# A change to a kernel

A Trainium2 kernel in raw Bass. Each change is traced through the code before it is run; then its result is given, and at the end why.

## The inputs

From the reference program:

~~~python
kernel_name = 'mk_gnn_preln_d2_gnn_r64_4edf25'
~~~

The reference program's inputs, by name, type and shape:

~~~text
x: float32 [100000, 64]
src: int32 [25000]
dst: int32 [25000]
edge_attr_32: float32 [25000, 32]
L0_gnn_W: float32 [64, 128]
L0_gnn_b: float32 [64]
L1_gnn_msg_w1: float32 [2, 96, 64]
L1_gnn_msg_b1: float32 [2, 64]
L1_gnn_msg_w2: float32 [2, 64, 64]
L1_gnn_msg_b2: float32 [2, 64]
L1_gnn_upd_w1: float32 [128, 64]
L1_gnn_upd_b1: float32 [64]
L1_gnn_upd_w2: float32 [64, 64]
L1_gnn_upd_b2: float32 [64]
~~~

## The kernel

This version passes the check below. Parts that the changes do not touch are left out, as marked.

~~~python
import concourse.bass as bass
from concourse import mybir
from collections import namedtuple
from contextlib import ExitStack
FP32 = mybir.dt.float32
I32 = mybir.dt.int32
BF16 = mybir.dt.bfloat16
ALU = mybir.AluOpType
ACT = mybir.ActivationFunctionType
AX = mybir.AxisListType
def gnn_program(nc, x, src, dst, edge_attr, gnn_w, gnn_b, msg_w1, msg_b1, msg_w2, msg_b2,
                upd_w1, upd_b1, upd_w2, upd_b2, out):
    N, D = x.shape
    E = src.shape[0]
    DE = edge_attr.shape[1]
    P = 128
    G = 16
    CHUNK = P * G
    NFULL = N // CHUNK
    STEPS = NFULL + 1
    PREST = (N - NFULL * CHUNK) // G
    assert PREST * G + NFULL * CHUNK == N
    Q = 4
    T = STEPS * Q
    assert (T - Q) * P < E <= T * P
    EPAD = T * P
    TF = E // P
    EREST = E - TF * P
    H = T // 2
    UNROLL = 4
    assert STEPS % UNROLL == 1
    GD = G * D
    QD = Q * D
    NBLK = GD // P
    R1 = D + 1
    EPS = 1e-5
    SENT = 1 << 17
    x1_d = nc.dram_tensor("x1_scratch", (N + EPAD, D), FP32, kind="Internal").ap()
    agg_d = nc.dram_tensor("agg_scratch", (N + EPAD, D), FP32, kind="Internal").ap()
    ctx = ExitStack()
    with ctx:
        def sb(name, shape, dt=FP32):
            return ctx.enter_context(nc.sbuf_tensor(name, shape, dt))
        def pb(name, cols):
            return ctx.enter_context(nc.psum_tensor(name, [P, cols], FP32))
        def sem(name):
            return ctx.enter_context(nc.semaphore(name))
        def sems(name, n):
            return [sem(f"{name}{k}") for k in range(n)]
        ident = sb("ident", [P, P])
        zeros = sb("zeros", [P, GD])
        ones = sb("ones", [1, P])
# ... lines 53 to 65 left out
        u1_bd = sb("u1_bd", [P, P])
        u2_bd = sb("u2_bd", [P, P])
        w1h = sb("w1h", [P, 2, P])
        w1e = sb("w1e", [P, Q, P])
# ... lines 70 to 72 left out
        w2u = sb("w2u", [P, D])
        b2c = sb("b2c", [D, 2])
        b2sum = sb("b2sum", [D, P])
        b2u = sb("b2u", [1, Q, D])
        b1c = sb("b1c", [P, 1])
        ub1c = sb("ub1c", [P, 1])
# ... lines 79 to 89 left out
        xin = [sb(f"xin{k}", [P, GD]) for k in range(UNROLL)]
        agg = [sb(f"agg{k}", [P, GD]) for k in range(2)]
        xc = [sb(f"xc{k}", [P, GD]) for k in range(2)]
        sq = sb("sq", [P, GD])
        h = [sb(f"h{k}", [P, GD]) for k in range(2)]
        hT = [sb(f"hT{k}", [P, GD]) for k in range(2)]
        xce = [sb(f"xce{k}", [P, QD]) for k in range(2)]
        sqe = sb("sqe", [P, QD])
        he = [sb(f"he{k}", [P, QD]) for k in range(2)]
        hTe = [sb(f"hTe{k}", [P, QD]) for k in range(2)]
        stats = sb("stats", [P, 3, G + Q])
        stat = stats[:, :, 0:G]
        state = stats[:, :, G:G + Q]
        eps = sb("eps", [P, 1])
        cols = [sb(f"cols{k}", [P, Q, 2]) for k in range(2)]
        same = [sb(f"same{k}", [P, Q, 2, P]) for k in range(2)]
        msg = [sb(f"msg{k}", [P, Q, R1]) for k in range(2)]
        run = [sb(f"run{k}", [P, Q, R1]) for k in range(2)]
        rdeg = sb("rdeg", [P, 2 * Q])
        ea = [sb(f"ea{k}", [P, Q * DE]) for k in range(UNROLL)]
        eaT = [sb(f"eaT{k}", [P, P]) for k in range(2)]
        hid = [sb(f"hid{k}", [P, Q * P]) for k in range(2)]
        psD = pb("psD", 512)
        psT = [pb(f"psT{k}", 512) for k in range(2)]
        psY = pb("psY", 1024)
        psE = pb("psE", 512)
        psR = pb("psR", 512)
        psH = pb("psH", 512)
        def wait(eng, s, value):
            if not isinstance(value, int) or value > 0:
                eng.wait_ge(s, value)
        def real(i):
            return not isinstance(i, int) or 0 <= i < STEPS
        def steps(eng, body, peel=2):
            turns = STEPS // UNROLL
            for u in range(UNROLL):
                body(u, 0, u)
            with eng.Fori(1, turns + 1 - peel) as k:
                for u in range(UNROLL):
                    body(k * UNROLL + u, k, u)
            for k in range(turns + 1 - peel, turns):
                for u in range(UNROLL):
                    body(k * UNROLL + u, k, u)
            body(STEPS - 1, turns, 0)
        FILLED_ROWS = 3
        psP = [psD, psH]
        w_loaded = sem("w_loaded")
# ... lines 137 to 156 left out
        a_stored = sems("a_stored", UNROLL)
        a_scat = sems("a_scat", UNROLL)
        b_x = sems("b_x", UNROLL)
        b_agg = sems("b_agg", 2)
        b_gath = sems("b_gath", UNROLL)
        b_ea = sems("b_ea", UNROLL)
        b_scat = sems("b_scat", UNROLL)
        b_stored = sems("b_stored", UNROLL)
        def stage(prefix, names):
            return namedtuple(prefix, names)(*(sem(f"{prefix}_{n}") for n in names))
        LN = ["sum", "xc", "sq", "ss", "std", "rstd", "h"]
        SEG = ["cols", "dstb", "same", "msg", "run_pe", "run", "deg", "rdeg", "rows"]
        ad = stage("ad", LN + ["tr0", "tr1", "hT0", "hT1", "y0", "y1", "x1_0", "x1"])
        ae = stage("ae", LN + SEG + ["tr", "hT", "w"])
        bd = stage("bd", LN + ["tr0", "tr1", "hT0", "hT1", "p0", "p1", "r0", "r1", "y0", "y1", "out"])
        be = stage("be", LN + SEG + ["tr", "hT", "eatr", "eaT", "hid_pe", "hid", "w"])
        fills = [(zeros, 0.0), (w_raw, 0.0), (u1_bd, 0.0), (u2_bd, 0.0), (w1h, 0.0), (w1e, 0.0), (ones, 1.0), (eps, EPS), (ones3, 1.0)]
        FILLED_ALL = FILLED_ROWS + len(fills)
        RUN_FILLED = 3
        W_DMAS = 2 * (2 + 2 + 2 + 2) + 2 * Q + 3
        SPARE_DMAS = -(-(EPAD // P) // G)
        block = ctx.enter_context(nc.Block())
        def node_chunk(t, i):
            return t[bass.ds(i * CHUNK, CHUNK), :].rearrange("(p g) d -> p (g d)", p=P)
        def node_rest(t):
            return t[NFULL * CHUNK:N, :].rearrange("(p g) d -> p (g d)", p=PREST)
        @block.sync
        def _(sp):
# ... lines 185 to 205 left out
            for a in range(2):
                lo = a * D
                for half in range(2):
                    sp.dma_start(w_raw[lo:lo + D, half, lo:lo + D], gnn_w[:, half * D:(half + 1) * D]
                                 ).then_inc(w_loaded, 16)
                sp.dma_start(u1_bd[lo:lo + D, lo:lo + D], upd_w1[0:D, :]).then_inc(w_loaded, 16)
                sp.dma_start(u2_bd[lo:lo + D, lo:lo + D], upd_w2[:, :]).then_inc(w_loaded, 16)
                for layer in range(2):
                    sp.dma_start(w1h[lo:lo + D, a, layer * D:(layer + 1) * D], msg_w1[layer, 0:D, :]
                                 ).then_inc(w_loaded, 16)
                sp.dma_start(ub1c[lo:lo + D, :], upd_b1.rearrange("(f o) -> f o", o=1)).then_inc(w_loaded, 16)
                sp.dma_start(b2c[:, a:a + 1], msg_b2[a, :].rearrange("(f o) -> f o", o=1)
                             ).then_inc(w_loaded, 16)
# ... lines 219 to 223 left out
            sp.dma_start(u1b[:, :], upd_w1[D:2 * D, :]).then_inc(w_loaded, 16)
            sp.dma_start(b1c[:, :], msg_b1.rearrange("l (f o) -> (l f) o", o=1)).then_inc(w_loaded, 16)
            def load_x(t, i, k, u, landed):
                if isinstance(i, int) and i == STEPS - 1:
                    sp.dma_start(xin[u][0:PREST, :], node_rest(t)).then_inc(landed[u], 16)
                else:
                    sp.dma_start(xin[u][:, :], node_chunk(t, i)).then_inc(landed[u], 16)
            def store_x(t, i, u, stored):
                if isinstance(i, int) and i == STEPS - 1:
                    sp.dma_start(node_rest(t), xin[u][0:PREST, :]).then_inc(stored[u], 16)
                else:
                    sp.dma_start(node_chunk(t, i), xin[u][:, :]).then_inc(stored[u], 16)
            load_x(x, 0, 0, 0, a_x)
            load_x(x, 1, 0, 1, a_x)
            load_x(x, 2, 0, 2, a_x)
# ... lines 239 to 244 left out
            def step_a(i, k, u):
                v = (u + 3) % UNROLL
                kv = k + (u + 3) // UNROLL
                if real(i - 1):
                    sp.wait_ge(a_stored[v], kv * 16)
                    sp.sem_inc(x1_landed, 1)
                if real(i + 3):
                    load_x(x, i + 3, kv, v, a_x)
                if isinstance(i, int) and i == STEPS - 1:
                    sp.dma_start(node_rest(agg_d), zeros[0:PREST, :]).then_inc(agg_zeroed, 16)
                else:
                    sp.dma_start(node_chunk(agg_d, i), zeros[:, :]).then_inc(agg_zeroed, 16)
                sp.wait_ge(ad.x1, i + 1)
                store_x(x1_d, i, u, a_stored)
            steps(sp, step_a)
            sp.wait_ge(a_stored[(STEPS - 1) % UNROLL], 16 * ((STEPS - 1) // UNROLL + 1))
            sp.sem_inc(x1_landed, 1)
            for u in range(UNROLL):
                sp.wait_ge(a_scat[u], 16 * Q * ((STEPS - 1 - u) // UNROLL + 1))
            def step_ea(i, k, u):
                wait(sp, be.eatr, i - UNROLL + 1)
                if isinstance(i, int) and i == STEPS - 1:
                    e0 = i * Q * P
                    nf = TF - i * Q
                    sp.dma_start(ea[u][:, 0:nf * DE].rearrange("p (q c) -> p q c", c=DE),
                                 edge_attr[e0:e0 + nf * P, :].rearrange("(q p) c -> p q c", p=P)
                                 ).then_inc(b_ea[u], 16)
                    sp.dma_start(ea[u][0:EREST, nf * DE:(nf + 1) * DE], edge_attr[e0 + nf * P:E, :]
                                 ).then_inc(b_ea[u], 16)
                else:
                    sp.dma_start(ea[u][:, :].rearrange("p (q c) -> p q c", c=DE),
                                 edge_attr[bass.ds(i * (Q * P), Q * P), :].rearrange("(q p) c -> p q c", p=P)
                                 ).then_inc(b_ea[u], 16)
            steps(sp, step_ea)
            def load_agg(i, s):
                sp.wait_ge(agg_landed, sp.value_load(need[0:1, 1, bass.ds(i, 1)], min_val=1, max_val=STEPS))
                if isinstance(i, int) and i == STEPS - 1:
                    sp.dma_start(agg[s][0:PREST, :], node_rest(agg_d)).then_inc(b_agg[s], 16)
                else:
                    sp.dma_start(agg[s][:, :], node_chunk(agg_d, i)).then_inc(b_agg[s], 16)
            load_x(x1_d, 0, 0, 0, b_x)
            load_agg(0, 0)
            load_x(x1_d, 1, 0, 1, b_x)
            load_x(x1_d, 2, 0, 2, b_x)
            def step_b(i, k, u):
                v = (u + 3) % UNROLL
                kv = k + (u + 3) // UNROLL
                wait(sp, b_stored[v], kv * 16)
                if real(i + 3):
                    load_x(x1_d, i + 3, kv, v, b_x)
                if not (isinstance(i, int) and i + 1 >= STEPS):
                    wait(sp, bd.p1, i)
                    load_agg(i + 1 if not isinstance(i, int) or i + 1 < NFULL else STEPS - 1, (u + 1) % 2)
                sp.wait_ge(bd.out, i + 1)
                store_x(out, i, u, b_stored)
            steps(sp, step_b)
            for u in range(UNROLL):
                sp.wait_ge(b_stored[u], 16 * ((STEPS - 1 - u) // UNROLL + 1))
        def norm_sum(dve, s, i, xv, st):
            wait(dve, s.xc, i)
            nc.vector.tensor_reduce(st[:, 0, :], xv, AX.X, ALU.add).then_inc(s.sum, 1)
        def norm_center(dve, s, i, xv, st, centered):
            n = xv.shape[1]
            wait(dve, s.h, i - 1)
            dve.wait_ge(s.sum, i + 1)
            nc.vector.scalar_tensor_tensor(out=centered[:, :].rearrange("p (g d) -> p g d", d=D),
                                           in0=st[:, 0, :].unsqueeze(2).to_broadcast([P, n, D]), scalar=-1.0 / D,
                                           in1=xv, op0=ALU.mult, op1=ALU.add).then_inc(s.xc, 1)
        def norm_square(act, s, i, centered, squared):
            act.wait_ge(s.xc, i + 1)
            wait(act, s.ss, i)
            nc.scalar.activation(squared[:, :], centered[:, :], ACT.Square, scale=D ** -0.5).then_inc(s.sq, 1)
        def norm_var(dve, s, i, squared, st):
            dve.wait_ge(s.sq, i + 1)
            nc.vector.tensor_reduce(st[:, 1, :], squared[:, :].rearrange("p (g d) -> p g d", d=D), AX.X,
                                    ALU.add).then_inc(s.ss, 1)
        def norm_std(act, s, i, st):
            act.wait_ge(s.ss, i + 1)
            nc.scalar.activation(st[:, 1, :], st[:, 1, :], ACT.Sqrt, bias=eps[:, 0:1]).then_inc(s.std, 1)
        def norm_rstd(dve, s, i, st):
            dve.wait_ge(s.std, i + 1)
            nc.vector.reciprocal(st[:, 2, :], st[:, 1, :]).then_inc(s.rstd, 1)
        def norm_relu(dve, s, i, centered, st, to, done=None):
            n = st.shape[2]
            dve.wait_ge(s.rstd, i + 1)
            nc.vector.scalar_tensor_tensor(out=to[:, :].rearrange("p (g d) -> p g d", d=D),
                                           in0=centered[:, :].rearrange("p (g d) -> p g d", d=D), scalar=0.0,
                                           in1=st[:, 2, :].unsqueeze(2).to_broadcast([P, n, D]),
                                           op0=ALU.max, op1=ALU.mult).then_inc(done or s.h, 1)
        def transposes(to, of, n, done):
            for j in range(n):
                last = nc.tensor.transpose(to[:, j * P:(j + 1) * P], of[:, j * P:(j + 1) * P], ident[:, :])
            last.then_inc(done, 1)
        def dst_columns(i, b):
            return nc.vector.tensor_copy(cols[b][:, :, :], dst_pair[:, bass.ds(i * Q, Q), :])
        def dst_rows(pe, s, i, b):
            pe.wait_ge(s.cols, i + 1)
            wait(pe, s.same, i)
            for q in range(Q):
                last = nc.tensor.transpose(psD[:, q * P:(q + 1) * P], cols[b][:, q, 0:1].to_broadcast([P, P]),
                                           ident[:, :])
            last.then_inc(s.dstb, 1)
        def dst_compare(dve, s, i, b):
            dve.wait_ge(s.dstb, i + 1)
            wait(dve, s.run_pe, Q * (i - 1))
            nc.vector.tensor_tensor(
                same[b][:, :, :, :],
                psD[:, :].rearrange("p (q o e) -> p q o e", q=Q, o=1).to_broadcast([P, Q, 2, P]),
                cols[b][:, :, :].unsqueeze(3).to_broadcast([P, Q, 2, P]), ALU.is_equal).then_inc(s.same, 1)
        def dst_sums(pe, s, i, b, tiles=range(Q)):
            pe.wait_ge(s.same, i + 1)
            pe.wait_ge(s.msg, i + 1)
            for q in tiles:
                to = psR[:, q * R1:(q + 1) * R1]
                before = run[b][:, q - 1, :] if q else run[1 - b][:, Q - 1, :]
                wait(pe, s.run, i * Q + q)
                nc.tensor.matmul(to, same[b][:, q, 0, :], msg[b][:, q, :], start=True, stop=False)
                nc.tensor.matmul(to, same[b][:, q, 1, :], before, start=False, stop=True).then_inc(s.run_pe, 1)
        def dst_sums_out(act, s, i, b, tiles):
            wait(act, s.rows, i - 1)
            for q in tiles:
                act.wait_ge(s.run_pe, i * Q + q + 1)
                nc.scalar.copy(run[b][:, q, :], psR[:, q * R1:(q + 1) * R1]).then_inc(s.run, 1)
        def dst_rows_out(dve, s, i, b, op, by):
            dve.wait_ge(s.run, (i + 1) * Q)
            nc.vector.tensor_scalar(rdeg[:, 0:Q], run[b][:, :, D], by, None, op).then_inc(s.deg, 1)
            dve.wait_ge(s.deg, i + 1)
            nc.vector.reciprocal(rdeg[:, Q:2 * Q], rdeg[:, 0:Q]).then_inc(s.rdeg, 1)
            dve.wait_ge(s.rdeg, i + 1)
            nc.vector.tensor_tensor(edge_rows[:, bass.ds(i * QD, QD)].rearrange("p (q d) -> p q d", d=D),
                                    run[b][:, :, 0:D], rdeg[:, Q:2 * Q].unsqueeze(2).to_broadcast([P, Q, D]),
                                    ALU.mult).then_inc(s.rows, 1)
# ... lines 377 to 387 left out
            def gather(table, j, landed):
                wait(pool, landed[j % UNROLL], 16 * Q * (j // UNROLL))
                for t in range(j * Q, (j + 1) * Q):
                    nc.gpsimd.indirect_dma_start(
                        out=edge_rows[:, t * D:(t + 1) * D], out_offset=None, in_=table,
                        in_offset=bass.IndirectOffsetOnAxis(ap=src_idx[:, t:t + 1], axis=0)
                    ).then_inc(landed[j % UNROLL], 16)
            def scatter(table, j, landed, op):
                wait(pool, landed[j % UNROLL], 16 * Q * (j // UNROLL))
                for t in range(j * Q, (j + 1) * Q):
                    nc.gpsimd.indirect_dma_start(
                        out=table, out_offset=bass.IndirectOffsetOnAxis(ap=end_idx[:, t:t + 1], axis=0),
                        in_=edge_rows[:, t * D:(t + 1) * D], in_offset=None, compute_op=op
                    ).then_inc(landed[j % UNROLL], 16)
# ... lines 402 to 428 left out
        def _(dve):
# ... lines 430 to 485 left out
            dve.wait_ge(need_ready, 7)
            nc.vector.tensor_reduce(need_f[:, 1, :], less[:, :, :], AX.X, ALU.add).then_inc(need_ready, 1)
            dve.wait_ge(need_ready, 8)
            nc.vector.tensor_scalar(need[:, :, :], need_f[:, :, :], 1.0, None, ALU.max).then_inc(need_ready, 1)
            dve.wait_ge(w_loaded, 16 * W_DMAS)
            nc.vector.tensor_tensor(b2sum[:, :], b2c[:, 0:1].to_broadcast([D, P]), b2c[:, 1:2].to_broadcast([D, P]),
                                    ALU.add).then_inc(w_prep, 1)
            dve.wait_ge(w_pe, 1)
            nc.vector.tensor_copy(w_bd[:, :, :], psT[0][:, 0:2 * P].rearrange("p (a c) -> p a c", a=2)
                                  ).then_inc(w_prep, 1)
            nc.vector.tensor_copy(w2t[:, :], psT[1][0:D, 0:P]).then_inc(w_prep, 1)
            dve.wait_ge(w_pe, 2)
            nc.vector.tensor_copy(w2u[:, :], psY[:, 0:D]).then_inc(w_prep, 1)
            nc.vector.tensor_copy(b2u[:, :, :], psY[0:1, D:2 * D].unsqueeze(1).to_broadcast([1, Q, D])
                                  ).then_inc(w_prep, 1)
            def edge_view(i):
                return edge_rows[:, bass.ds(i * QD, QD)].rearrange("p (q d) -> p q d", d=D)
            def node_view(u):
                return xin[u][:, :].rearrange("p (g d) -> p g d", d=D)
            def sums_a(i, k, u):
                if real(i):
                    dve.wait_ge(a_x[u], 16 * (k + 1))
                    norm_sum(dve, ad, i, node_view(u), stat)
                    dve.wait_ge(a_gath[u], 16 * Q * (k + 1))
                    norm_sum(dve, ae, i, edge_view(i), state)
            def center_a(i, u):
                if real(i):
                    norm_center(dve, ad, i, node_view(u), stat, xc[u % 2])
                    norm_center(dve, ae, i, edge_view(i), state, xce[u % 2])
            def columns(s, i, b):
                if real(i):
                    dst_columns(i, b).then_inc(s.cols, 1)
            columns(ae, 0, 0)
            sums_a(0, 0, 0)
            center_a(0, 0)
            sums_a(1, 0, 1)
            def step_a(i, k, u):
# ... lines 523 to 528 left out
                norm_rstd(dve, ae, i, stats)
                wait(dve, ad.tr1, i - 1)
                norm_relu(dve, ae, i, xc[b], stat, h[b], ad.h)
                wait(dve, ae.tr, i - 1)
                norm_relu(dve, ae, i, xce[b], state, he[b])
                sums_a(i + 2, k + (u + 2) // UNROLL, (u + 2) % UNROLL)
# ... lines 535 to 538 left out
            dst_rows_out(dve, ae, STEPS - 1, 0, ALU.max, 1.0)
            def sums_be(i, k, u):
                if real(i):
                    dve.wait_ge(b_gath[u], 16 * Q * (k + 1))
                    norm_sum(dve, be, i, edge_view(i), state)
            def center_be(i, b):
                if real(i):
                    norm_center(dve, be, i, edge_view(i), state, xce[b])
            columns(be, 0, 0)
            sums_be(0, 0, 0)
            center_be(0, 0)
            sums_be(1, 0, 1)
            def step_be(i, k, u):
                b = u % 2
                norm_var(dve, be, i, sqe, state)
                center_be(i + 1, 1 - b)
                norm_rstd(dve, be, i, state)
                dst_compare(dve, be, i, b)
                columns(be, i + 1, 1 - b)
                wait(dve, be.tr, i - 1)
                norm_relu(dve, be, i, xce[b], state, he[b])
                sums_be(i + 2, k + (u + 2) // UNROLL, (u + 2) % UNROLL)
                if real(i - 2):
                    dst_rows_out(dve, be, i - 2, b, ALU.add, 1e-8)
            steps(dve, step_be)
            dst_rows_out(dve, be, STEPS - 2, 1, ALU.add, 1e-8)
            dst_rows_out(dve, be, STEPS - 1, 0, ALU.add, 1e-8)
            def sums_bd(i, k, u):
                if real(i):
                    dve.wait_ge(b_x[u], 16 * (k + 1))
                    norm_sum(dve, bd, i, node_view(u), stat)
            def center_bd(i, u):
                if real(i):
                    norm_center(dve, bd, i, node_view(u), stat, xc[u % 2])
            def finish_bd(i, u):
                if real(i):
                    dve.wait_ge(bd.y1, i + 1)
                    nc.vector.tensor_tensor(xin[u][:, :], psY[:, :], xin[u][:, :], ALU.add).then_inc(bd.out, 1)
            sums_bd(0, 0, 0)
            center_bd(0, 0)
            sums_bd(1, 0, 1)
            def step_bd(i, k, u):
                norm_var(dve, bd, i, sq, stat)
                center_bd(i + 1, (u + 1) % UNROLL)
                norm_rstd(dve, bd, i, stat)
                wait(dve, bd.tr1, i - 1)
                norm_relu(dve, bd, i, xc[u % 2], stat, h[u % 2])
                sums_bd(i + 2, k + (u + 2) // UNROLL, (u + 2) % UNROLL)
                finish_bd(i - 1, (u - 1) % UNROLL)
            steps(dve, step_bd)
            finish_bd(STEPS - 1, 0)
        @block.scalar
        def _(act):
            def node_square(s, i, b):
                if real(i):
                    norm_square(act, s, i, xc[b], sq)
            def edge_square(s, i, b):
                if real(i):
                    norm_square(act, s, i, xce[b], sqe)
            def transposed_out(s, i, b, half):
                act.wait_ge((s.tr0, s.tr1)[half], i + 1)
                nc.scalar.copy(hT[b][:, half * 512:(half + 1) * 512], psT[half][:, :]
                               ).then_inc((s.hT0, s.hT1)[half], 1)
            def x1_out(i, u, half):
                if real(i):
                    act.wait_ge((ad.y0, ad.y1)[half], i + 1)
                    nc.scalar.copy(xin[u][:, half * 512:(half + 1) * 512], psY[:, half * 512:(half + 1) * 512]
                                   ).then_inc((ad.x1_0, ad.x1)[half], 1)
            def msg_a(i, b):
                act.wait_ge(ae.w, i + 1)
                wait(act, ae.run_pe, Q * (i - 1))
                if isinstance(i, int) and i < 2:
                    act.wait_ge(run_filled, RUN_FILLED)
                nc.scalar.copy(msg[b][:, :, 0:D], psH[:, 0:QD].rearrange("p (q d) -> p q d", d=D)
                               ).then_inc(ae.msg, 1)
            node_square(ad, 0, 0)
            edge_square(ae, 0, 0)
            def step_a(i, k, u):
# ... lines 617 to 621 left out
                if real(i - 1):
# ... lines 623 to 625 left out
                    x1_out(i - 1, (u - 1) % UNROLL, 1)
                wait(act, ad.y1, i - 1)
                transposed_out(ad, i, b, 0)
                act.wait_ge(ae.tr, i + 1)
                wait(act, ae.w, i - 1)
                nc.scalar.copy(hTe[b][:, :], psE[:, 0:QD]).then_inc(ae.hT, 1)
                transposed_out(ad, i, b, 1)
                msg_a(i, b)
            steps(act, step_a)
            dst_sums_out(act, ae, STEPS - 1, 0, range(Q))
            for half in range(2):
                x1_out(STEPS - 1, 0, half)
            edge_square(be, 0, 0)
            def step_be(i, k, u):
                b = u % 2
                norm_std(act, be, i, state)
                edge_square(be, i + 1, 1 - b)
                if real(i - 1):
                    dst_sums_out(act, be, i - 1, 1 - b, range(Q))
                act.wait_ge(be.eatr, i + 1)
                wait(act, be.hid_pe, i - 1)
                nc.scalar.copy(hTe[b][:, :], psE[:, 0:QD]).then_inc(be.hT, 1)
                nc.scalar.copy(eaT[b][:, :], psE[:, QD:QD + P]).then_inc(be.eaT, 1)
                act.wait_ge(be.hid_pe, i + 1)
                wait(act, be.w, i - 1)
                nc.scalar.activation(hid[b][:, :], psH[:, :], ACT.Relu, bias=b1c[:, 0:1]).then_inc(be.hid, 1)
                act.wait_ge(be.w, i + 1)
                wait(act, be.run_pe, Q * (i - 1))
                nc.scalar.copy(msg[b][:, :, 0:D], psY[:, 0:QD].rearrange("p (q d) -> p q d", d=D)
                               ).then_inc(be.msg, 1)
            steps(act, step_be)
            dst_sums_out(act, be, STEPS - 1, 0, range(Q))
            node_square(bd, 0, 0)
            def step_bd(i, k, u):
                b = u % 2
                norm_std(act, bd, i, stat)
                node_square(bd, i + 1, 1 - b)
                wait(act, bd.p1, i - 1)
                for half in range(2):
                    transposed_out(bd, i, b, half)
                for half in range(2):
                    act.wait_ge((bd.p0, bd.p1)[half], i + 1)
                    wait(act, (bd.y0, bd.y1)[half], i)
                    nc.scalar.activation(hid[half][:, :], psP[half][:, :], ACT.Relu, bias=ub1c[:, 0:1]
                                         ).then_inc((bd.r0, bd.r1)[half], 1)
            steps(act, step_bd)
        @block.tensor
        def _(pe):
            pe.wait_ge(pool_const, 6)
            for k, to in enumerate((psH, psE, psR)):
                pe.wait_ge(rows_conv, k + 1)
                for a in range(2):
                    last = nc.tensor.transpose(to[:, a * H:(a + 1) * H], rows_f[k][:, a * P:(a + 1) * P],
                                               ident[0:H, 0:H])
                last.then_inc(idxT, 1)
            pe.wait_ge(w_loaded, 16 * W_DMAS)
            for half in range(2):
                nc.tensor.transpose(psT[0][:, half * P:(half + 1) * P], w_raw[:, half, :], ident[:, :])
            nc.tensor.transpose(psT[1][0:D, 0:P], w2[:, :], ident[:, :]).then_inc(w_pe, 1)
            pe.wait_ge(w_prep, 3)
            nc.tensor.matmul(psY[:, 0:D], w2t[:, :], u1b[:, :], start=True, stop=True)
            nc.tensor.matmul(psY[:, D:2 * D], b2sum[:, :], u1b[:, :], start=True, stop=True).then_inc(w_pe, 1)
            pe.wait_ge(w_prep, 5)
            pe.wait_ge(idx_ready, 2)
            def norm_transposes(s, i, b):
                pe.wait_ge(s.h, i + 1)
                for half in range(2):
                    wait(pe, (s.hT0, s.hT1)[half], i)
                    transposes(psT[half], h[b][:, half * 512:(half + 1) * 512], 4, (s.tr0, s.tr1)[half])
            def by_nodes(s, i, half, source, weights, bias, ready, done, read, add=None):
                to = psY[:, half * 512:(half + 1) * 512]
                wait(pe, read, i)
                nc.tensor.matmul(to, ones3[:, :], bias3[:, bias, :], start=True, stop=False)
                if add is not None:
                    nc.tensor.matmul(to, ident[:, :], add[:, half * 512:(half + 1) * 512], start=False, stop=False)
                pe.wait_ge(ready, i + 1)
                for j in range(4):
                    last = nc.tensor.matmul(to[:, j * P:(j + 1) * P], source[:, j * P:(j + 1) * P], weights,
                                            start=False, stop=j == 3)
                last.then_inc(done, 1)
            pe.wait_ge(bias_moved, 16 * 6)
            dst_rows(pe, ae, 0, 0)
            def step_a(i, k, u):
                b = u % 2
                norm_transposes(ad, i, b)
                pe.wait_ge(ae.h, i + 1)
                wait(pe, ae.hT, i)
                transposes(psE[:, 0:QD], he[b], 2, ae.tr)
                if real(i + 1):
                    dst_rows(pe, ae, i + 1, 1 - b)
                pe.wait_ge(ae.hT, i + 1)
                wait(pe, ae.msg, i)
                for j in range(2):
                    last = nc.tensor.matmul(psH[:, j * P:(j + 1) * P], hTe[b][:, j * P:(j + 1) * P],
                                            w_bd[:, 1, :], start=True, stop=True)
                last.then_inc(ae.w, 1)
                for half in range(2):
                    by_nodes(ad, i, half, hT[b][:, half * 512:(half + 1) * 512], w_bd[:, 0, :], 0,
                             (ad.hT0, ad.hT1)[half], (ad.y0, ad.y1)[half], (ad.x1_0, ad.x1)[half], xin[u])
                    dst_sums(pe, ae, i, b, range(2 * half, 2 * half + 2))
            steps(pe, step_a)
            dst_rows(pe, be, 0, 0)
            def step_be(i, k, u):
                b = u % 2
                pe.wait_ge(be.h, i + 1)
                wait(pe, be.eaT, i)
                transposes(psE[:, 0:QD], he[b], 2, be.tr)
                pe.wait_ge(b_ea[u], 16 * (k + 1) if not (isinstance(i, int) and i == STEPS - 1) else 16 * (k + 2))
                transposes(psE[:, QD:QD + P], ea[u], 1, be.eatr)
                if real(i + 1):
                    dst_rows(pe, be, i + 1, 1 - b)
                pe.wait_ge(be.hT, i + 1)
                wait(pe, be.hid, i)
                for a in range(2):
                    nc.tensor.matmul(psH[:, a * QD:(a + 1) * QD], w1h[:, a, :], hTe[b][:, :], start=a == 0,
                                     stop=False)
                pe.wait_ge(be.eaT, i + 1)
                for q in range(Q):
                    at = ((q % 2) * 2 + q // 2) * P
                    last = nc.tensor.matmul(psH[:, at:at + P], w1e[:, q, :], eaT[b][:, :], start=False,
                                            stop=q == Q - 1)
                last.then_inc(be.hid_pe, 1)
                wait(pe, be.msg, i)
                nc.tensor.matmul(psY[:, 0:QD], ones[0:1, :], b2u[0:1, :, :], start=True, stop=False)
                pe.wait_ge(be.hid, i + 1)
                for q in range(Q):
                    at = ((q % 2) * 2 + q // 2) * P
                    last = nc.tensor.matmul(psY[:, q * D:(q + 1) * D], hid[b][:, at:at + P], w2u[:, :],
                                            start=False, stop=q == Q - 1)
                last.then_inc(be.w, 1)
                dst_sums(pe, be, i, b)
            steps(pe, step_be)
            def step_bd(i, k, u):
                b = u % 2
                norm_transposes(bd, i, b)
                pe.wait_ge(b_agg[b], 16 * (k * 2 + u // 2 + 1))
                for half in range(2):
                    pe.wait_ge((bd.hT0, bd.hT1)[half], i + 1)
                    wait(pe, (bd.r0, bd.r1)[half], i)
                    nc.tensor.matmul(psP[half][:, :], u1_bd[:, :], hT[b][:, half * 512:(half + 1) * 512],
                                     start=True, stop=False)
                    for j in range(4):
                        at = half * 512 + j * P
                        last = nc.tensor.matmul(psP[half][:, j * P:(j + 1) * P], agg[b][:, at:at + P],
                                                ident[:, :], start=False, stop=j == 3)
                    last.then_inc((bd.p0, bd.p1)[half], 1)
                for half in range(2):
                    by_nodes(bd, i, half, hid[half], u2_bd[:, :], 1, (bd.r0, bd.r1)[half],
                             (bd.y0, bd.y1)[half], bd.out)
            steps(pe, step_bd)
_INS = ['x', 'src', 'dst', 'edge_attr_32', 'L0_gnn_W', 'L0_gnn_b', 'L1_gnn_msg_w1', 'L1_gnn_msg_b1',
        'L1_gnn_msg_w2', 'L1_gnn_msg_b2', 'L1_gnn_upd_w1', 'L1_gnn_upd_b1', 'L1_gnn_upd_w2', 'L1_gnn_upd_b2']
def kernel(**inputs):
    import numpy as _np
    import concourse.bacc as _bacc
    from concourse import mybir as _mybir
    from concourse.bass_utils import run_bass_kernel_spmd as _run
    nc = _bacc.Bacc("TRN2", target_bir_lowering=False, num_devices=1)
    arrays, args = {}, []
    for name in _INS:
        a = _np.ascontiguousarray(inputs[name])
        arrays[f"in_{name}"] = a
        args.append(nc.dram_tensor(f"in_{name}", a.shape, _mybir.dt.from_np(a.dtype), kind="ExternalInput").ap())
    shape = inputs['x'].shape
    args.append(nc.dram_tensor("out", shape, _mybir.dt.float32, kind="ExternalOutput").ap())
    gnn_program(nc, *args)
    r = _run(nc, [arrays], core_ids=[0])
    return r.results[0]["out"]
~~~

## The check

Each version is built for the chip and then run in the instruction-level simulator with its race detector on. The run must end, and the outputs must be finite and agree with the reference within bounds. A version can fail by a data race, a semaphore race, a deadlock, NaN or inf, wrong values, a read of memory that it has not written, or a refusal by the build. The simulator fills memory that was never written with NaN and refuses most reads of bytes that still belong to an earlier tile.

## Change 1, to the kernel above

~~~diff
--- before.py
+++ after.py
@@ -108,6 +108,7 @@
         rdeg = sb("rdeg", [P, 2 * Q])
         ea = [sb(f"ea{k}", [P, Q * DE]) for k in range(UNROLL)]
         eaT = [sb(f"eaT{k}", [P, P]) for k in range(2)]
+        res = [sb(f"res{k}", [P, GD]) for k in range(2)]
         hid = [sb(f"hid{k}", [P, Q * P]) for k in range(2)]
         psD = pb("psD", 512)
         psT = [pb(f"psT{k}", 512) for k in range(2)]
@@ -120,8 +121,10 @@
                 eng.wait_ge(s, value)
         def real(i):
             return not isinstance(i, int) or 0 <= i < STEPS
-        def steps(eng, body, peel=2):
+        def steps(eng, body, peel=2, lead=0, lag=0):
             turns = STEPS // UNROLL
+            for i in range(-lead, 0):
+                body(i, i // UNROLL, i % UNROLL)
             for u in range(UNROLL):
                 body(u, 0, u)
             with eng.Fori(1, turns + 1 - peel) as k:
@@ -130,7 +133,8 @@
             for k in range(turns + 1 - peel, turns):
                 for u in range(UNROLL):
                     body(k * UNROLL + u, k, u)
-            body(STEPS - 1, turns, 0)
+            for i in range(STEPS - 1, STEPS + lag):
+                body(i, i // UNROLL, i % UNROLL)
         FILLED_ROWS = 3
         psP = [psD, psH]
         w_loaded = sem("w_loaded")
@@ -168,7 +172,7 @@
         SEG = ["cols", "dstb", "same", "msg", "run_pe", "run", "deg", "rdeg", "rows"]
         ad = stage("ad", LN + ["tr0", "tr1", "hT0", "hT1", "y0", "y1", "x1_0", "x1"])
         ae = stage("ae", LN + SEG + ["tr", "hT", "w"])
-        bd = stage("bd", LN + ["tr0", "tr1", "hT0", "hT1", "p0", "p1", "r0", "r1", "y0", "y1", "out"])
+        bd = stage("bd", LN + ["tr0", "tr1", "hT0", "hT1", "p0", "p1", "r0", "r1", "y0", "y1", "out0", "out"])
         be = stage("be", LN + SEG + ["tr", "hT", "eatr", "eaT", "hid_pe", "hid", "w"])
         fills = [(zeros, 0.0), (w_raw, 0.0), (u1_bd, 0.0), (u2_bd, 0.0), (w1h, 0.0), (w1e, 0.0), (ones, 1.0), (eps, EPS), (ones3, 1.0)]
         FILLED_ALL = FILLED_ROWS + len(fills)
@@ -228,11 +232,11 @@
                     sp.dma_start(xin[u][0:PREST, :], node_rest(t)).then_inc(landed[u], 16)
                 else:
                     sp.dma_start(xin[u][:, :], node_chunk(t, i)).then_inc(landed[u], 16)
-            def store_x(t, i, u, stored):
+            def store_x(of, t, i, u, stored):
                 if isinstance(i, int) and i == STEPS - 1:
-                    sp.dma_start(node_rest(t), xin[u][0:PREST, :]).then_inc(stored[u], 16)
+                    sp.dma_start(node_rest(t), of[0:PREST, :]).then_inc(stored[u], 16)
                 else:
-                    sp.dma_start(node_chunk(t, i), xin[u][:, :]).then_inc(stored[u], 16)
+                    sp.dma_start(node_chunk(t, i), of[:, :]).then_inc(stored[u], 16)
             load_x(x, 0, 0, 0, a_x)
             load_x(x, 1, 0, 1, a_x)
             load_x(x, 2, 0, 2, a_x)
@@ -255,7 +259,7 @@
                 else:
                     sp.dma_start(node_chunk(agg_d, i), zeros[:, :]).then_inc(agg_zeroed, 16)
                 sp.wait_ge(ad.x1, i + 1)
-                store_x(x1_d, i, u, a_stored)
+                store_x(xin[u], x1_d, i, u, a_stored)
             steps(sp, step_a)
             sp.wait_ge(a_stored[(STEPS - 1) % UNROLL], 16 * ((STEPS - 1) // UNROLL + 1))
             sp.sem_inc(x1_landed, 1)
@@ -282,22 +286,19 @@
                     sp.dma_start(agg[s][0:PREST, :], node_rest(agg_d)).then_inc(b_agg[s], 16)
                 else:
                     sp.dma_start(agg[s][:, :], node_chunk(agg_d, i)).then_inc(b_agg[s], 16)
-            load_x(x1_d, 0, 0, 0, b_x)
-            load_agg(0, 0)
-            load_x(x1_d, 1, 0, 1, b_x)
-            load_x(x1_d, 2, 0, 2, b_x)
+            for i in range(2):
+                load_x(x1_d, i, 0, i, b_x)
             def step_b(i, k, u):
-                v = (u + 3) % UNROLL
-                kv = k + (u + 3) // UNROLL
-                wait(sp, b_stored[v], kv * 16)
+                if real(i + 1):
+                    wait(sp, bd.p1, i)
+                    load_agg(i + 1, (u + 1) % 2)
+                if real(i - 1):
+                    sp.wait_ge(bd.out, i)
                 if real(i + 3):
-                    load_x(x1_d, i + 3, kv, v, b_x)
-                if not (isinstance(i, int) and i + 1 >= STEPS):
-                    wait(sp, bd.p1, i)
-                    load_agg(i + 1 if not isinstance(i, int) or i + 1 < NFULL else STEPS - 1, (u + 1) % 2)
-                sp.wait_ge(bd.out, i + 1)
-                store_x(out, i, u, b_stored)
-            steps(sp, step_b)
+                    load_x(x1_d, i + 3, k + (u + 3) // UNROLL, (u + 3) % UNROLL, b_x)
+                if real(i - 1):
+                    store_x(res[(u + 1) % 2], out, i - 1, (u - 1) % UNROLL, b_stored)
+            steps(sp, step_b, lead=1, lag=1)
             for u in range(UNROLL):
                 sp.wait_ge(b_stored[u], 16 * ((STEPS - 1 - u) // UNROLL + 1))
         def norm_sum(dve, s, i, xv, st):
@@ -514,6 +515,7 @@
                     norm_center(dve, ae, i, edge_view(i), state, xce[u % 2])
             def columns(s, i, b):
                 if real(i):
+                    wait(dve, s.same, i - 1)
                     dst_columns(i, b).then_inc(s.cols, 1)
             columns(ae, 0, 0)
             sums_a(0, 0, 0)
@@ -544,25 +546,22 @@
             def center_be(i, b):
                 if real(i):
                     norm_center(dve, be, i, edge_view(i), state, xce[b])
-            columns(be, 0, 0)
-            sums_be(0, 0, 0)
-            center_be(0, 0)
-            sums_be(1, 0, 1)
             def step_be(i, k, u):
                 b = u % 2
-                norm_var(dve, be, i, sqe, state)
-                center_be(i + 1, 1 - b)
-                norm_rstd(dve, be, i, state)
-                dst_compare(dve, be, i, b)
-                columns(be, i + 1, 1 - b)
-                wait(dve, be.tr, i - 1)
-                norm_relu(dve, be, i, xce[b], state, he[b])
-                sums_be(i + 2, k + (u + 2) // UNROLL, (u + 2) % UNROLL)
-                if real(i - 2):
-                    dst_rows_out(dve, be, i - 2, b, ALU.add, 1e-8)
-            steps(dve, step_be)
-            dst_rows_out(dve, be, STEPS - 2, 1, ALU.add, 1e-8)
-            dst_rows_out(dve, be, STEPS - 1, 0, ALU.add, 1e-8)
+                columns(be, i, b)
+                if real(i + 1):
+                    norm_var(dve, be, i + 1, sqe, state)
+                center_be(i + 2, b)
+                if real(i - 1):
+                    dst_compare(dve, be, i - 1, 1 - b)
+                if real(i + 1):
+                    norm_rstd(dve, be, i + 1, state)
+                    wait(dve, be.tr, i)
+                    norm_relu(dve, be, i + 1, xce[1 - b], state, he[1 - b])
+                sums_be(i + 3, k + (u + 3) // UNROLL, (u + 3) % UNROLL)
+                if real(i - 3):
+                    dst_rows_out(dve, be, i - 3, 1 - b, ALU.add, 1e-8)
+            steps(dve, step_be, lead=3, lag=3)
             def sums_bd(i, k, u):
                 if real(i):
                     dve.wait_ge(b_x[u], 16 * (k + 1))
@@ -570,23 +569,26 @@
             def center_bd(i, u):
                 if real(i):
                     norm_center(dve, bd, i, node_view(u), stat, xc[u % 2])
-            def finish_bd(i, u):
-                if real(i):
-                    dve.wait_ge(bd.y1, i + 1)
-                    nc.vector.tensor_tensor(xin[u][:, :], psY[:, :], xin[u][:, :], ALU.add).then_inc(bd.out, 1)
-            sums_bd(0, 0, 0)
-            center_bd(0, 0)
-            sums_bd(1, 0, 1)
+            def finish_bd(i, u, half):
+                if real(i):
+                    cols_of = slice(half * 512, (half + 1) * 512)
+                    dve.wait_ge((bd.y0, bd.y1)[half], i + 1)
+                    nc.vector.tensor_tensor(res[u % 2][:, cols_of], psY[:, cols_of], xin[u][:, cols_of], ALU.add
+                                            ).then_inc((bd.out0, bd.out)[half], 1)
             def step_bd(i, k, u):
-                norm_var(dve, bd, i, sq, stat)
                 center_bd(i + 1, (u + 1) % UNROLL)
-                norm_rstd(dve, bd, i, stat)
-                wait(dve, bd.tr1, i - 1)
-                norm_relu(dve, bd, i, xc[u % 2], stat, h[u % 2])
+                if real(i - 1):
+                    wait(dve, b_stored[(u + 1) % UNROLL], 16 * (k + (u - 3) // UNROLL + 1))
+                finish_bd(i - 1, (u - 1) % UNROLL, 0)
+                if real(i + 1):
+                    norm_var(dve, bd, i + 1, sq, stat)
+                finish_bd(i - 1, (u - 1) % UNROLL, 1)
+                if real(i + 1):
+                    norm_rstd(dve, bd, i + 1, stat)
+                    wait(dve, bd.tr1, i)
+                    norm_relu(dve, bd, i + 1, xc[(u + 1) % 2], stat, h[(u + 1) % 2])
                 sums_bd(i + 2, k + (u + 2) // UNROLL, (u + 2) % UNROLL)
-                finish_bd(i - 1, (u - 1) % UNROLL)
-            steps(dve, step_bd)
-            finish_bd(STEPS - 1, 0)
+            steps(dve, step_bd, lead=2, lag=1)
         @block.scalar
         def _(act):
             def node_square(s, i, b):
@@ -635,40 +637,49 @@
             dst_sums_out(act, ae, STEPS - 1, 0, range(Q))
             for half in range(2):
                 x1_out(STEPS - 1, 0, half)
-            edge_square(be, 0, 0)
             def step_be(i, k, u):
                 b = u % 2
-                norm_std(act, be, i, state)
-                edge_square(be, i + 1, 1 - b)
-                if real(i - 1):
-                    dst_sums_out(act, be, i - 1, 1 - b, range(Q))
-                act.wait_ge(be.eatr, i + 1)
-                wait(act, be.hid_pe, i - 1)
-                nc.scalar.copy(hTe[b][:, :], psE[:, 0:QD]).then_inc(be.hT, 1)
-                nc.scalar.copy(eaT[b][:, :], psE[:, QD:QD + P]).then_inc(be.eaT, 1)
-                act.wait_ge(be.hid_pe, i + 1)
-                wait(act, be.w, i - 1)
-                nc.scalar.activation(hid[b][:, :], psH[:, :], ACT.Relu, bias=b1c[:, 0:1]).then_inc(be.hid, 1)
-                act.wait_ge(be.w, i + 1)
-                wait(act, be.run_pe, Q * (i - 1))
-                nc.scalar.copy(msg[b][:, :, 0:D], psY[:, 0:QD].rearrange("p (q d) -> p q d", d=D)
-                               ).then_inc(be.msg, 1)
-            steps(act, step_be)
-            dst_sums_out(act, be, STEPS - 1, 0, range(Q))
-            node_square(bd, 0, 0)
+                if real(i + 1):
+                    norm_std(act, be, i + 1, state)
+                if real(i):
+                    act.wait_ge(be.eatr, i + 1)
+                    wait(act, be.hid_pe, i - 1)
+                    nc.scalar.copy(hTe[b][:, :], psE[:, 0:QD]).then_inc(be.hT, 1)
+                    nc.scalar.copy(eaT[b][:, :], psE[:, QD:QD + P]).then_inc(be.eaT, 1)
+                if real(i - 2):
+                    dst_sums_out(act, be, i - 2, b, range(0, 1))
+                edge_square(be, i + 2, b)
+                if real(i - 1):
+                    act.wait_ge(be.hid_pe, i)
+                    wait(act, be.w, i - 2)
+                    nc.scalar.activation(hid[1 - b][:, :], psH[:, :], ACT.Relu, bias=b1c[:, 0:1]
+                                         ).then_inc(be.hid, 1)
+                if real(i - 2):
+                    dst_sums_out(act, be, i - 2, b, range(1, 3))
+                if real(i - 1):
+                    act.wait_ge(be.w, i)
+                    wait(act, be.run_pe, Q * (i - 2))
+                    nc.scalar.copy(msg[1 - b][:, :, 0:D], psY[:, 0:QD].rearrange("p (q d) -> p q d", d=D)
+                                   ).then_inc(be.msg, 1)
+                if real(i - 2):
+                    dst_sums_out(act, be, i - 2, b, range(3, 4))
+            steps(act, step_be, lead=2, lag=2)
             def step_bd(i, k, u):
                 b = u % 2
-                norm_std(act, bd, i, stat)
+                if real(i):
+                    wait(act, bd.p1, i - 1)
+                    for half in range(2):
+                        transposed_out(bd, i, b, half)
                 node_square(bd, i + 1, 1 - b)
-                wait(act, bd.p1, i - 1)
-                for half in range(2):
-                    transposed_out(bd, i, b, half)
-                for half in range(2):
-                    act.wait_ge((bd.p0, bd.p1)[half], i + 1)
-                    wait(act, (bd.y0, bd.y1)[half], i)
-                    nc.scalar.activation(hid[half][:, :], psP[half][:, :], ACT.Relu, bias=ub1c[:, 0:1]
-                                         ).then_inc((bd.r0, bd.r1)[half], 1)
-            steps(act, step_bd)
+                if real(i + 1):
+                    norm_std(act, bd, i + 1, stat)
+                if real(i):
+                    for half in range(2):
+                        act.wait_ge((bd.p0, bd.p1)[half], i + 1)
+                        wait(act, (bd.y0, bd.y1)[half], i)
+                        nc.scalar.activation(hid[half][:, :], psP[half][:, :], ACT.Relu, bias=ub1c[:, 0:1]
+                                             ).then_inc((bd.r0, bd.r1)[half], 1)
+            steps(act, step_bd, lead=1)
         @block.tensor
         def _(pe):
             pe.wait_ge(pool_const, 6)
@@ -724,55 +735,67 @@
                              (ad.hT0, ad.hT1)[half], (ad.y0, ad.y1)[half], (ad.x1_0, ad.x1)[half], xin[u])
                     dst_sums(pe, ae, i, b, range(2 * half, 2 * half + 2))
             steps(pe, step_a)
-            dst_rows(pe, be, 0, 0)
             def step_be(i, k, u):
                 b = u % 2
-                pe.wait_ge(be.h, i + 1)
-                wait(pe, be.eaT, i)
-                transposes(psE[:, 0:QD], he[b], 2, be.tr)
-                pe.wait_ge(b_ea[u], 16 * (k + 1) if not (isinstance(i, int) and i == STEPS - 1) else 16 * (k + 2))
-                transposes(psE[:, QD:QD + P], ea[u], 1, be.eatr)
-                if real(i + 1):
-                    dst_rows(pe, be, i + 1, 1 - b)
-                pe.wait_ge(be.hT, i + 1)
-                wait(pe, be.hid, i)
-                for a in range(2):
-                    nc.tensor.matmul(psH[:, a * QD:(a + 1) * QD], w1h[:, a, :], hTe[b][:, :], start=a == 0,
-                                     stop=False)
-                pe.wait_ge(be.eaT, i + 1)
-                for q in range(Q):
-                    at = ((q % 2) * 2 + q // 2) * P
-                    last = nc.tensor.matmul(psH[:, at:at + P], w1e[:, q, :], eaT[b][:, :], start=False,
-                                            stop=q == Q - 1)
-                last.then_inc(be.hid_pe, 1)
-                wait(pe, be.msg, i)
-                nc.tensor.matmul(psY[:, 0:QD], ones[0:1, :], b2u[0:1, :, :], start=True, stop=False)
-                pe.wait_ge(be.hid, i + 1)
-                for q in range(Q):
-                    at = ((q % 2) * 2 + q // 2) * P
-                    last = nc.tensor.matmul(psY[:, q * D:(q + 1) * D], hid[b][:, at:at + P], w2u[:, :],
-                                            start=False, stop=q == Q - 1)
-                last.then_inc(be.w, 1)
-                dst_sums(pe, be, i, b)
-            steps(pe, step_be)
+                if real(i):
+                    pe.wait_ge(be.h, i + 1)
+                    wait(pe, be.eaT, i)
+                    transposes(psE[:, 0:QD], he[b], 2, be.tr)
+                    pe.wait_ge(b_ea[u], 16 * (k + (2 if isinstance(i, int) and i == STEPS - 1 else 1)))
+                    transposes(psE[:, QD:QD + P], ea[u], 1, be.eatr)
+                if real(i - 2):
+                    dst_sums(pe, be, i - 2, b, range(0, 1))
+                if real(i - 1):
+                    pe.wait_ge(be.hT, i)
+                    wait(pe, be.hid, i - 1)
+                    for a in range(2):
+                        nc.tensor.matmul(psH[:, a * QD:(a + 1) * QD], w1h[:, a, :], hTe[1 - b][:, :], start=a == 0,
+                                         stop=False)
+                    pe.wait_ge(be.eaT, i)
+                    for q in range(Q):
+                        at = ((q % 2) * 2 + q // 2) * P
+                        last = nc.tensor.matmul(psH[:, at:at + P], w1e[:, q, :], eaT[1 - b][:, :], start=False,
+                                                stop=q == Q - 1)
+                    last.then_inc(be.hid_pe, 1)
+                if real(i - 2):
+                    dst_sums(pe, be, i - 2, b, range(1, 2))
+                if real(i):
+                    dst_rows(pe, be, i, b)
+                if real(i - 2):
+                    dst_sums(pe, be, i - 2, b, range(2, 3))
+                if real(i - 1):
+                    wait(pe, be.msg, i - 1)
+                    nc.tensor.matmul(psY[:, 0:QD], ones[0:1, :], b2u[0:1, :, :], start=True, stop=False)
+                    pe.wait_ge(be.hid, i)
+                    for q in range(Q):
+                        at = ((q % 2) * 2 + q // 2) * P
+                        last = nc.tensor.matmul(psY[:, q * D:(q + 1) * D], hid[1 - b][:, at:at + P], w2u[:, :],
+                                                start=False, stop=q == Q - 1)
+                    last.then_inc(be.w, 1)
+                if real(i - 2):
+                    dst_sums(pe, be, i - 2, b, range(3, 4))
+            steps(pe, step_be, lag=2)
             def step_bd(i, k, u):
                 b = u % 2
-                norm_transposes(bd, i, b)
-                pe.wait_ge(b_agg[b], 16 * (k * 2 + u // 2 + 1))
-                for half in range(2):
-                    pe.wait_ge((bd.hT0, bd.hT1)[half], i + 1)
-                    wait(pe, (bd.r0, bd.r1)[half], i)
-                    nc.tensor.matmul(psP[half][:, :], u1_bd[:, :], hT[b][:, half * 512:(half + 1) * 512],
-                                     start=True, stop=False)
-                    for j in range(4):
-                        at = half * 512 + j * P
-                        last = nc.tensor.matmul(psP[half][:, j * P:(j + 1) * P], agg[b][:, at:at + P],
-                                                ident[:, :], start=False, stop=j == 3)
-                    last.then_inc((bd.p0, bd.p1)[half], 1)
-                for half in range(2):
-                    by_nodes(bd, i, half, hid[half], u2_bd[:, :], 1, (bd.r0, bd.r1)[half],
-                             (bd.y0, bd.y1)[half], bd.out)
-            steps(pe, step_bd)
+                if real(i):
+                    norm_transposes(bd, i, b)
+                if real(i - 1):
+                    for half in range(2):
+                        by_nodes(bd, i - 1, half, hid[half], u2_bd[:, :], 1, (bd.r0, bd.r1)[half],
+                                 (bd.y0, bd.y1)[half], (bd.out0, bd.out)[half])
+                if real(i):
+                    pe.wait_ge(b_agg[b], 16 * (k * 2 + u // 2 + 1))
+                    for half in range(2):
+                        pe.wait_ge((bd.hT0, bd.hT1)[half], i + 1)
+                        wait(pe, (bd.r0, bd.r1)[half], i)
+                        nc.tensor.matmul(psP[half][:, :], u1_bd[:, :], hT[b][:, half * 512:(half + 1) * 512],
+                                         start=True, stop=False)
+                        for j in range(4):
+                            at = half * 512 + j * P
+                            last = nc.tensor.matmul(psP[half][:, j * P:(j + 1) * P], agg[b][:, at:at + P],
+                                                    ident[:, :], start=False, stop=j == 3)
+                        last.then_inc((bd.p0, bd.p1)[half], 1)
+            steps(pe, step_bd, lag=1)
 _INS = ['x', 'src', 'dst', 'edge_attr_32', 'L0_gnn_W', 'L0_gnn_b', 'L1_gnn_msg_w1', 'L1_gnn_msg_b1',
         'L1_gnn_msg_w2', 'L1_gnn_msg_b2', 'L1_gnn_upd_w1', 'L1_gnn_upd_b1', 'L1_gnn_upd_w2', 'L1_gnn_upd_b2']
 def kernel(**inputs):
~~~

### Trace

1. Hunks in order.
 - `res`: two `[P, GD]` SBUF tiles.
 - `steps`: gains `lead` and `lag`; the tail runs from `STEPS - 1` to `STEPS + lag - 1`.
 - `bd`: gains semaphore `out0`.
 - `store_x`: takes its source tile; phase A passes `xin[u]`.
 - SP `step_b`: agg load, x load, then the store of chunk i-1 from `res`; lead 1, lag 1.
 - `columns`: new wait on `s.same`.
 - DVE `step_be`: skewed, lead 3, lag 3. DVE `step_bd`: skewed, `finish_bd` in halves into `res`, wait on `b_stored`.
 - ACT `step_be` and `step_bd`: skewed; be splits `dst_sums_out` into tiles 0, 1-2, 3.
 - PE `step_be` (lag 2) and `step_bd` (lag 1): skewed; `dst_sums` cut into four pieces; psE, psH, psD, psY, psR involved.

2. Loop indices. Is k or u wrong on a lead trip? i=-3 gives k=-1, u=1. DVE be then calls `sums_be(0, -1+4//4=0, 0)`. i=-2 gives `center_be(0, 0)` and `sums_be(1, 0, 1)`; i=-1 gives var, rstd, relu of 0, `center_be(1, 1)` and `sums_be(2, 0, 2)`. The old tail `(STEPS-1, turns, 0)` equals `i//4, i%4`, since STEPS % 4 == 1. In the dynamic loop i runs from 4 to 4·turns-5, so i-3 ≥ 1 and i+3 ≤ 4·turns-2, below the partial chunk 4·turns. The partial chunk is met only as a Python int. The indices hold.

3. SP phase B. Trip -1: `load_agg(0, 0)`, x chunk 2 into slot 2. Trip 0: agg 1, x 3. Trip 1: `bd.p1` ≥ 1, agg 2 into slot 0; `bd.out` ≥ 1, x 4 into `xin[0]`, store chunk 0 from `res[0]`. Slot (i+3)%4 last held chunk i-1, whose second half increments `bd.out` to i. The first half is earlier in the VectorE queue, which the Trainium skill's TensorE page calls strict FIFO. That page speaks of issue, so completion is checked further: PE's half-0 reuse waits on `out0` separately, and the DVE's flush between operations, described in the Vector page, keeps the next operation from starting until the pipe empties only where that operation is held. That same page warns that this flush is no data-visibility fence for a read after write. Between the two halves `norm_var` also waits for ACT's `sq`, but that alone proves no landing. Phase A relies on the same form, with SP waiting only on `ad.x1` after two ACT writes. A completion fault here would need the second half's completed write to overtake the first; nothing printed suggests it, and this stays a small residue.

4. `res` reuse. `finish_bd(i-1)` overwrites the tile of chunk i-3, stored on `b_stored[(i-3)%4]`, and (u-3)%4 = (u+1)%4. Required value `16 * (k + (u - 3) // UNROLL + 1)`: i=3 gives 16 on slot 0; i=4 gives 16·(1-1+1)=16 on slot 1; i=STEPS (k=turns, u=1) gives 16·turns on slot 2, where chunk 4·turns-2 is store number turns. i=1 and 2 give 0, skipped correctly. The store of i-3 is issued in SP trip i-2, so there is no cycle. Closed.

5. bd cycles. PE trip i: transposes i, `by_nodes` i-1, first layer i. `by_nodes` i-1 waits r of i-1 (ACT trip i-1) and out0/out ≥ i-1 (DVE trip i-1). DVE trip i: finish half 0 needs y0 from that; then var i+1 lets ACT's std i+1 go; then ACT relu i. ACT's square i+1 needs center i+1, the first item of DVE trip i. hid is rewritten only after `y0`/`y1` ≥ i. psP waits r ≥ i. No cycle, and each psY half (512 fp32) is one bank guarded by its own semaphore.

6. be, DVE hazards. `center_be(i+2)` overwrites `xce[b]`, guarded by h ≥ i+1. relu i+1 overwrites `he[1-b]`, guarded by tr ≥ i. `columns(i)` overwrites `cols[b]`; same ≥ i-1 means the compare of i-2 is done, and that compare waited on `dstb` of i-2, so PE's read is done too. `same[1-b]` for i-1 waits run_pe ≥ 4(i-2), so the sums of i-3 are complete. `norm_sum(i+3)` waits xc ≥ i+3. sqe for i+2 waits ss ≥ i+2. All close.

7. be, PE against ACT in trip i. PE: tr/eatr i, tile 0 of i-2, hid_pe i-1, tile 1, `dst_rows` i, tile 2, w i-1, tile 3. ACT: std i+1, hT/eaT i, tile 0, square i+2, hid i-1, tiles 1-2, msg i-1, tile 3. Tile 1 waits ACT's tile 0 copy, already behind it. `dst_rows` i waits same ≥ i, the compare in DVE trip i, which needs only dstb and run_pe from PE trip i-1. Square i+2 needs center i+2, ahead of that compare. Tile 3 follows w in PE and msg in ACT. The sequences agree.

8. be banks. psE is rewritten after eaT ≥ i. psH for i-1 waits hid ≥ i-1. psY waits msg ≥ i-1. psR's next tile waits run ≥ i·4+q, so every prior tile is copied out. psD waits same ≥ i. run[b] is rewritten after rows ≥ i-3, which DVE trip i-1 supplies. hid[1-b] waits w ≥ i-2; msg[1-b] waits run_pe ≥ 4(i-2). Closed.

9. Phase seams. The first be psY and psH writes follow be.hT ≥ 1, which ACT issues after `x1_out`. The first psD and psP writes in bd follow PE's last `dst_sums`, which waited same and msg ≥ STEPS. DVE enters be after `dst_rows_out(dve, ae, STEPS - 1, 0, ALU.max, 1.0)`, so run, same and he are free. SP needs agg before x 2; by the time DVE needs x 2, it has finished all be rows.

10. Hidden lines. The ae `columns` call sits in the left-out part of `step_a`; its wait needs only compare i-1 when chunk i+1 is loaded. Pool's B loop is left out: rows of j now come in the trip after sums j+5 where sums j+3 sufficed, which matters only if Pool puts a scatter ahead of those gathers. It cannot be decided from the printed lines.

11. Space and legality. `res` adds 8 KiB per partition (GD=1024); the total cannot be formed. The new add has one PSUM input, psY, and `res` is written by both halves before the store.

12. Forecast: every rewritten order closes. The riskiest new access is the overwrite of `res` under its outgoing store, closed by `wait(dve, b_stored[(u + 1) % UNROLL], ...)`. The residue is Pool's hidden order and SBUF space. A pass is expected.

Verdict before the run: it passes the check (chance of passing: 82 in 100).

### Result

The version passed the check.

## Why change 1 passed

A near version failed with a data race:

~~~text
RaceCondition: Single-core race (core 0)
WRITE(xin2) without proper synchronization with prior op WRITE(xin2) that updates b_x2 to 16, but this WRITE only waited on b_x2 >= 0. Both are SDMA packets (numbered per (queue, engine) ring, over the whole run, in the order their producers registered them): prior is packets on HWDGE queue of SP (qSPDynamicHW) engines 0,1,2,3,4,5,6,7,8,9,10,11,12,13,14,15 (#256 on engine 0); current is packets on HWDGE queue of SP (qSPDynamicHW) engines 0,1,2,3,4,5,6,7,8,9,10,11,12,13,14,15 (#258 on engine 0): same ring (engine 0), but no packet from #256 up to (not including) #258 carries DMB or WB, and a bi [cut]
[cut]
~~~

From that version to this one:

~~~diff
--- before.py
+++ after.py
@@ -287,5 +287,5 @@
                 else:
                     sp.dma_start(agg[s][:, :], node_chunk(agg_d, i)).then_inc(b_agg[s], 16)
-            for i in range(3):
+            for i in range(2):
                 load_x(x1_d, i, 0, i, b_x)
             def step_b(i, k, u):
~~~

The easiest place to break is the x prefetch at the head of SP's phase B. `steps(sp, step_b, lead=1, lag=1)` begins with i=-1, for which `body(i, i // UNROLL, i % UNROLL)` gives k=-1, u=3. There `load_x(x1_d, i + 3, k + (u + 3) // UNROLL, (u + 3) % UNROLL, b_x)` loads chunk 2 into `xin[2]`, on `b_x[2]`. The prologue must therefore stop at chunk 1, and `for i in range(2):` does that. Each of chunks 0, 1 and 2 is then loaded once.

The near version had `for i in range(3):`. Its prologue loaded chunk 2, and trip -1 loaded it again. The message names exactly this: WRITE(xin2) against a prior WRITE(xin2) "that updates b_x2 to 16", with only "b_x2 >= 0" waited on. Nothing in trip -1 orders them: `load_agg(0, 0)` waits on `agg_landed`, not on `b_x[2]`, and `if real(i - 1):` skips the `bd.out` wait. The bytes were the same, but the two writes had no order.

The deciding rule is in the message: packets of one ring without a barrier do not order two writes. The Trainium skill's DMA page agrees: two DMAs through the same engine are not ordered, and the completion semaphore is what orders them.

From trip 1 on, `sp.wait_ge(bd.out, i)` precedes each reload of a slot.

The trace in hindsight. The forecast was right. Step 3 comes nearest: "Trip -1: `load_agg(0, 0)`, x chunk 2 into slot 2" is true, and so are its later trips. It never sets that load beside `for i in range(2):`, so the one-line margin shown by the near run goes unstated.

Step 10 is false in its counts: "rows of j now come in the trip after sums j+5 where sums j+3 sufficed". In the new `step_be`, `sums_be(i + 3, ...)` precedes the rows of i-3 in the same trip, so sums through j+6 come first; before, they ran through j+4. It also rested on Pool's left-out lines.

The pass settles, for the simulator, Pool's order, SBUF space and step 3's doubt about the two halves. The chip was not run.

To carry over. When a prefetch loop gains lead trips, list which chunks the prologue loads and which the negative trips load, and check that each buffer slot is filled exactly once before its first guarded reuse.
